# Softmax denominators folded into the attention value product, with the take and norm stages, the Pool start-up memsets and the constants reworked to match

A Trainium2 kernel in raw Bass, reviewed for correctness before it was run.

## The reference

~~~python
import numpy as np
import jax
import jax.numpy as jnp
def _softmax(x, axis=-1):
    return jax.nn.softmax(x, axis=axis)
def _gelu(x):
    return jax.nn.gelu(x, approximate=True)
def _silu(x):
    return jax.nn.silu(x)
def _sigmoid(x):
    return jax.nn.sigmoid(x)
def _layernorm(x, axis=-1, eps=1e-05):
    m = jnp.mean(x, axis=axis, keepdims=True)
    v = jnp.var(x, axis=axis, keepdims=True)
    return (x - m) / jnp.sqrt(v + eps)
def _scatter_add(tgt, idx, src, axis=0):
    return tgt.at[idx].add(src)
def _segment_sum(src, seg, n):
    return jax.ops.segment_sum(src, seg, n)
kernel_name = 'mk_prb_d1_jaxref_r8_28bbe6'
def setup_inputs(seed: int=0):
    np.random.seed(seed)
    _w = jnp.asarray
    def _L0_attn_setup():
        import jax, jax.numpy as jnp
        import numpy as np
        D_MODEL = 256
        NUM_HEADS = 16
        THETA = 10000.0
        def _rope(t, cos, sin):
            x_even = t[..., 0::2]
            x_odd = t[..., 1::2]
            rot = jnp.stack((-x_odd, x_even), axis=-1).reshape(t.shape)
            return t * cos + rot * sin
        key = jax.random.key(seed)
        ks = jax.random.split(key, 5)
        bs, S, d = (4, 256, D_MODEL)
        std = (2.0 / (d + d)) ** 0.5
        x = jax.random.normal(ks[0], (bs, S, d), dtype=jnp.float32)
        wq = jax.random.normal(ks[1], (d, d), dtype=jnp.float32) * std
        wk = jax.random.normal(ks[2], (d, d), dtype=jnp.float32) * std
        wv = jax.random.normal(ks[3], (d, d), dtype=jnp.float32) * std
        wo = jax.random.normal(ks[4], (d, d), dtype=jnp.float32) * std
        return {'x': x, 'wq': wq, 'wk': wk, 'wv': wv, 'wo': wo}
    _L0_attn_in = _L0_attn_setup()
    def _L0_ffn_setup():
        import jax, jax.numpy as jnp
        import numpy as np
        E, K, H, I = (64, 6, 256, 176)
        NS = 2
        IS = NS * I
        CAP = 32
        T_TOKENS = (1, 128)
        SCALE = 0.02
        def _moe_infer(x, gate_w, w_gate, w_up, w_down):
            T = x.shape[0]
            TK = T * K
            logits = x @ gate_w.T
            scores = jax.nn.softmax(logits, axis=-1)
            topk_w, topk_i = jax.lax.top_k(scores, K)
            flat_i = topk_i.reshape(-1)
            flat_w = topk_w.reshape(-1)
            token_ids = jnp.arange(TK, dtype=jnp.int32) // K
            order = jnp.argsort(flat_i)
            sorted_e = flat_i[order]
            counts = jnp.bincount(flat_i, length=E)
            starts = jnp.concatenate([jnp.zeros((1,), counts.dtype), jnp.cumsum(counts)[:-1]])
            pos_sorted = jnp.arange(TK) - starts[sorted_e]
            pos = jnp.zeros((TK,), jnp.int32).at[order].set(pos_sorted.astype(jnp.int32))
            valid = pos < CAP
            slot = jnp.where(valid, pos, CAP)
            buf = jnp.zeros((E, CAP + 1, H), x.dtype).at[flat_i, slot].set(x[token_ids])
            g = jnp.einsum('ech,ehi->eci', buf, w_gate)
            u = jnp.einsum('ech,ehi->eci', buf, w_up)
            y = jnp.einsum('eci,eih->ech', jax.nn.silu(g) * u, w_down)
            out_slots = y[flat_i, slot] * (flat_w * valid)[:, None]
            return out_slots.reshape(T, K, H).sum(axis=1)
        key = jax.random.key(seed)
        ks = jax.random.split(key, 8)
        f32 = jnp.float32
        return {'hidden_states': jax.random.normal(ks[0], (*T_TOKENS, H), f32), 'gate_w': jax.random.normal(ks[1], (E, H), f32) * SCALE, 'w_gate': jax.random.normal(ks[2], (E, H, I), f32) * SCALE, 'w_up': jax.random.normal(ks[3], (E, H, I), f32) * SCALE, 'w_down': jax.random.normal(ks[4], (E, I, H), f32) * SCALE, 'sw_gate': jax.random.normal(ks[5], (H, IS), f32) * SCALE, 'sw_up': jax.random.normal(ks[6], (H, IS), f32) * SCALE, 'sw_down': jax.random.normal(ks[7], (IS, H), f32) * SCALE}
    _L0_ffn_in = _L0_ffn_setup()
    _d = {'L0_attn_x': _L0_attn_in['x'], 'L0_attn_wq': _L0_attn_in['wq'], 'L0_attn_wk': _L0_attn_in['wk'], 'L0_attn_wv': _L0_attn_in['wv'], 'L0_attn_wo': _L0_attn_in['wo'], 'L0_ffn_gate_w': _L0_ffn_in['gate_w'], 'L0_ffn_w_gate': _L0_ffn_in['w_gate'], 'L0_ffn_w_up': _L0_ffn_in['w_up'], 'L0_ffn_w_down': _L0_ffn_in['w_down'], 'L0_ffn_sw_gate': _L0_ffn_in['sw_gate'], 'L0_ffn_sw_up': _L0_ffn_in['sw_up'], 'L0_ffn_sw_down': _L0_ffn_in['sw_down']}
    _x0 = _d['L0_attn_x']
    _d['L0_attn_x'] = jax.random.normal(jax.random.fold_in(jax.random.key(seed), 1), (4, 512, 256), dtype=_x0.dtype)
    del _x0
    return _d
def reference(L0_attn_x, L0_attn_wq, L0_attn_wk, L0_attn_wv, L0_attn_wo, L0_ffn_gate_w, L0_ffn_w_gate, L0_ffn_w_up, L0_ffn_w_down, L0_ffn_sw_gate, L0_ffn_sw_up, L0_ffn_sw_down):
    def _L0_attn_ref(x, wq, wk, wv, wo):
        import jax, jax.numpy as jnp
        import numpy as np
        D_MODEL = 256
        NUM_HEADS = 16
        THETA = 10000.0
        def _rope(t, cos, sin):
            x_even = t[..., 0::2]
            x_odd = t[..., 1::2]
            rot = jnp.stack((-x_odd, x_even), axis=-1).reshape(t.shape)
            return t * cos + rot * sin
        bs, S, d = x.shape
        H = NUM_HEADS
        dk = d // H
        q = (x @ wq.T).reshape(bs, S, H, dk).transpose(0, 2, 1, 3)
        k = (x @ wk.T).reshape(bs, S, H, dk).transpose(0, 2, 1, 3)
        v = (x @ wv.T).reshape(bs, S, H, dk).transpose(0, 2, 1, 3)
        half = dk // 2
        inv_freq = THETA ** (-2.0 * jnp.arange(half, dtype=jnp.float32) / dk)
        pos = jnp.arange(S, dtype=jnp.float32)
        ang = pos[:, None] * inv_freq[None, :]
        cos = jnp.repeat(jnp.cos(ang), 2, axis=-1)
        sin = jnp.repeat(jnp.sin(ang), 2, axis=-1)
        q = _rope(q, cos, sin)
        k = _rope(k, cos, sin)
        scale = 1.0 / jnp.sqrt(jnp.asarray(dk, dtype=x.dtype))
        attn = jnp.einsum('bhqd,bhkd->bhqk', q, k) * scale
        causal = jnp.tril(jnp.ones((S, S), dtype=bool))
        attn = jnp.where(causal, attn, -jnp.inf)
        probs = jax.nn.softmax(attn, axis=-1)
        out = jnp.einsum('bhqk,bhkd->bhqd', probs, v)
        out = out.transpose(0, 2, 1, 3).reshape(bs, S, d)
        return out @ wo.T
    def _L0_ffn_ref(hidden_states, gate_w, w_gate, w_up, w_down, sw_gate, sw_up, sw_down):
        import jax, jax.numpy as jnp
        import numpy as np
        E, K, H, I = (64, 6, 256, 176)
        NS = 2
        IS = NS * I
        CAP = 32
        T_TOKENS = (1, 128)
        SCALE = 0.02
        def _moe_infer(x, gate_w, w_gate, w_up, w_down):
            T = x.shape[0]
            TK = T * K
            logits = x @ gate_w.T
            scores = jax.nn.softmax(logits, axis=-1)
            topk_w, topk_i = jax.lax.top_k(scores, K)
            flat_i = topk_i.reshape(-1)
            flat_w = topk_w.reshape(-1)
            token_ids = jnp.arange(TK, dtype=jnp.int32) // K
            order = jnp.argsort(flat_i)
            sorted_e = flat_i[order]
            counts = jnp.bincount(flat_i, length=E)
            starts = jnp.concatenate([jnp.zeros((1,), counts.dtype), jnp.cumsum(counts)[:-1]])
            pos_sorted = jnp.arange(TK) - starts[sorted_e]
            pos = jnp.zeros((TK,), jnp.int32).at[order].set(pos_sorted.astype(jnp.int32))
            valid = pos < CAP
            slot = jnp.where(valid, pos, CAP)
            buf = jnp.zeros((E, CAP + 1, H), x.dtype).at[flat_i, slot].set(x[token_ids])
            g = jnp.einsum('ech,ehi->eci', buf, w_gate)
            u = jnp.einsum('ech,ehi->eci', buf, w_up)
            y = jnp.einsum('eci,eih->ech', jax.nn.silu(g) * u, w_down)
            out_slots = y[flat_i, slot] * (flat_w * valid)[:, None]
            return out_slots.reshape(T, K, H).sum(axis=1)
        orig_shape = hidden_states.shape
        x = hidden_states.reshape(-1, orig_shape[-1])
        y = _moe_infer(x, gate_w, w_gate, w_up, w_down).reshape(orig_shape)
        shared = jax.nn.silu(hidden_states @ sw_gate) * (hidden_states @ sw_up) @ sw_down
        return y + shared
    x = L0_attn_x
    xn = _layernorm(x, axis=-1)
    x = x + _L0_attn_ref(xn, L0_attn_wq, L0_attn_wk, L0_attn_wv, L0_attn_wo) + _L0_ffn_ref(xn, L0_ffn_gate_w, L0_ffn_w_gate, L0_ffn_w_up, L0_ffn_w_down, L0_ffn_sw_gate, L0_ffn_sw_up, L0_ffn_sw_down)
    return x
_drawn_inputs = setup_inputs
def setup_inputs(seed=0):
    import zlib
    import numpy as np
    out = dict(_drawn_inputs(seed))
    spreads = {}
    factors = {'L0_ffn_gate_w': 8.0,
     'L0_ffn_w_gate': 8.0,
     'L0_ffn_w_up': 8.0,
     'L0_ffn_w_down': 8.0,
     'L0_ffn_sw_gate': 2.924,
     'L0_ffn_sw_up': 2.894,
     'L0_ffn_sw_down': 2.888}
    for name, (base, spread) in spreads.items():
        noise = np.random.default_rng([zlib.crc32(name.encode()), seed]).standard_normal(out[name].shape)
        drawn = base * np.exp(spread * noise) if base else spread * noise
        out[name] = jnp.asarray(drawn.astype(out[name].dtype))
    for name, factor in factors.items():
        out[name] = (out[name] * factor).astype(out[name].dtype)
    return out
~~~

## The kernel before

This version passed the check below.

Parts that the change does not touch are left out, as marked.

~~~python
from contextlib import ExitStack
import concourse.bass as bass
from concourse import mybir
ALU = mybir.AluOpType
ACT = mybir.ActivationFunctionType
AX = mybir.AxisListType
F32 = mybir.dt.float32
BF16 = mybir.dt.bfloat16
U32 = mybir.dt.uint32
P = 128
B, S, D = 4, 512, 256
T = B * S
NC = T // P
CB = S // P
H, DK = 16, 16
HB = P // DK
E, TOPK, CAP, I = 64, 6, 32, 176
IH = I // 2
IS = 2 * I
EG = P // CAP
NG = E // EG
NU = B * 2
NA = 2 * NU
NT = 6
KQ = NT * DK
KM = KQ + 3
EPS = 1e-5
BIG = 3.0e38
SM = [(0, 128), (128, 128), (256, 96)]
NDV = 2 + 3 * EG
C_ID, C_COS, C_SIN, C_BASE, C_OWN, C_PERM, C_TRI, C_M1, C_M2, C_IDS, C_END = (
    0, 128, 640, 1152, 1216, 1220, 1348, 1476, 1604, 1732, 1764)
def score_fills():
    first = [(qc, h, n) for qc, n in ((0, 4), (1, 2), (2, 1), (3, 1)) for h in range(0, 4, n)]
    second = [(kc, h, n) for kc, n in ((0, 1), (1, 1), (2, 2), (3, 4)) for h in range(0, 4, n)]
    return first, second
FIRST, SECOND = score_fills()
NF = len(FIRST)
PT_OFF = [0, 4 * 512, 4 * (512 + 384), 4 * (512 + 384 + 256)]
PT_W = 4 * (512 + 384 + 256 + 128)
MAX_Q = ((0, 1, 2), (3, 4, 5), (6, 7, 8), (9, 10))
EXP_Q = ((), (0, 1, 2), (3, 4, 5, 6), (7, 8, 9, 10))
def schedule():
# ... lines 44 to 52 left out
    SUMS = [(12, 1), (12, 3)] + [(13, q) for q in range(4)] + [(14, 1), (14, 3)] + [(s, q) for s in (15, 16) for q in range(4)]
    PROJ_STEPS = (2, 4, 6, 7, 8, 9)
    for s in range(2, NA + 3):
# ... lines 56 to 62 left out
        if s % 4 == 1 and s < NA:
            fill.append(("V", s // 4))
        if 6 < s < NA - 1 and s % 4 != 2:
            fill.append(("sh", ((s - 3) // 4, (s - 3) % 4)))
        if s in (NA - 1, NA):
            fill += [("sh", (B - 1, m)) for m in ((0, 1) if s == NA - 1 else (2,))]
        if 6 <= s < NA + 2 and s % 4 == 2:
            fill += [("fin", s - 6 + i) for i in range(CB)]
        if s < NA + 2:
            for q in range(4):
                out.append(("att", (s, q)))
                if s >= 4 and s % 2 == 0:
                    out.append(("norm", ((s - 4) // 2, q)))
                if s == NA + 1:
                    out += [("norm", (NU - 1, q)), ("fsh", NC - CB + q), ("fin", NC - CB + q)]
                if (s, q) in SUMS:
                    c = SUMS.index((s, q))
                    out += [("comb", c)] + [("gather", c + CB)] * (c + CB < NC)
                if s == 3 and q == 1:
                    out.append(("qk", 2))
                out += experts[0][q:q + 1]
                if q >= 3:
                    out += experts[1][:1]
                    experts[1] = experts[1][1:]
        unit = (s - 3) // 2 if s >= 3 and s % 2 == 1 else NU
        if unit < NU - 1:
            out.append(("take", unit))
        if s < NA:
            out += fill[:1] + [("mT", s)]
            fill = fill[1:]
        while experts[1] or fill:
            out += experts[1][:1] + fill[:1]
            experts[1], fill = experts[1][1:], fill[1:]
        if s % 2 == 0 and 4 <= s and s // 2 + 1 < NU:
            out.append(("qk", s // 2 + 1))
        if s == 11:
            out += [("gather", i) for i in range(CB)]
# ... lines 100 to 103 left out
SCHED = schedule()
RING = {"wT": (1, "act"), "xT": (1, "act"), "lg": (1, "act"), "pos": (1, "dve"), "wperm": (1, "act"),
        "proj": (2, "dve"), "V": (2, "act"), "mT": (1, "act"), "xg": (1, "act"), "gu": (1, "dve"),
        "aT": (1, "act"), "dn": (1, "act"), "sh": (2, "dve"), "fsh": (1, "dve"), "fin": (1, "dve")}
EARLY_BANKS = 5
# ... lines 109 to 124 left out
FILL, EMPTIED, BANKS, BEFORE = ring_counts()
LAST_EARLY = FILL[("pos", 1)]
def program(nc, x, wq, wk, wv, wo, gate_w, w_gate, w_up, w_down, sw_gate, sw_up, sw_down, const, out):
    xn_rows = nc.dram_tensor("xn_rows", (T, D), F32, kind="Internal").ap()
    y_rows = nc.dram_tensor("y_rows", (1 + E * CAP, D), F32, kind="Internal").ap()
    parts_d = nc.dram_tensor("parts_d", (2, 2, 3, DK, HB, S), BF16, kind="Internal").ap()
    with ExitStack() as ctx:
        def sb(name, shape, dt=F32):
            return ctx.enter_context(nc.sbuf_tensor(name, shape, dt))
        def bank(name):
            return ctx.enter_context(nc.psum_tensor(name, [P, 512], F32))
        def sem(name):
            return ctx.enter_context(nc.semaphore(name))
        cst = sb("cst", [P, C_END])
        cstb = sb("cstb", [P, C_END - C_TRI], BF16)
        identb = sb("identb", [P, P], BF16)
        onesb = sb("onesb", [P, P], BF16)
        onehat = sb("onehat", [P, 2, 32])
        graw = sb("graw", [E, D])
        wT = sb("wT", [P, 4, 2, D])
        gT = sb("gT", [P, 2, E])
        swg = sb("swg", [P, 2, IS])
        swu = sb("swu", [P, 2, IS])
        swd = sb("swd", [P, 3, D])
        acc = sb("acc", [P, NC, D])
        xnT = sb("xnT", [P, 2, T])
        st6 = sb("st6", [P, B, CB, 6])
# ... lines 152 to 173 left out
        L = carve(NC * (E + 2)).rearrange("p (c e) -> p c e", c=NC)
# ... lines 175 to 214 left out
        rot1, rot2 = rots[:, 0, :, :], rots[:, 1, :, :]
        parts = sb("parts", [P, 2, 3, S], BF16)
        q6 = sb("q6", [P, 2, HB, S], BF16)
        k6 = sb("k6", [P, 2, HB, S], BF16)
        mx = sb("mx", [P, CB, 4])
        mres = sb("mres", [P, CB, 4])
        mp = sb("mp", [P, 2, CB, 3, 4], BF16)
        mrow = sb("mrow", [12, 2, S], BF16)
        denom = sb("denom", [P, S])
        wdn_flat = wdn[:, :, :, :, :].rearrange("p a e k d -> p (a e k d)")
        NGB = 4
        gb = [m[:, i * TOPK * D:(i + 1) * TOPK * D].rearrange("p (k d) -> p k d", k=TOPK)
              for m in (wdn_flat, wgu_mem) for i in range(NGB // 2)]
        ysum = wdn_flat[:, 2 * TOPK * D:(2 * TOPK + 1) * D]
        pmax = [bank(f"pmax{i}") for i in range(2)]
        psc = [bank(f"psc{i}") for i in range(2)]
        pO = bank("pO")
        pD = bank("pD")
        ring = [bank(f"ring{i}") for i in range(2)] + psc + [pO]
        id_in = sem("id_in"); c_in = sem("c_in"); w_in = sem("w_in"); sw_in = sem("sw_in")
        x_in = [sem(f"x_in{b}") for b in range(B)]
        xn_out = sem("xn_out")
        const_b = sem("const_b"); rsum_ready = sem("rsum_ready"); pool_set = sem("pool_set");
        var_ready = sem("var_ready"); std_ready = sem("std_ready")
        xn_ready = sem("xn_ready")
        ring_full = sem("ring_full"); act_emptied = sem("act_emptied"); dve_emptied = sem("dve_emptied")
        mask_ready = sem("mask_ready"); negtop_ready = sem("negtop_ready"); ex_ready = sem("ex_ready")
        cum_ready = sem("cum_ready"); onehot_ready = sem("onehot_ready"); onehot_used = sem("onehot_used"); taken = sem("taken")
        pos1_ready = sem("pos1_ready")
        weights_ready = sem("weights_ready"); got_ready = sem("got_ready")
# ... lines 245 to 262 left out
        def emptied(eng, stage, k=None):
            n = FILL[stage] + (RING[stage[0]][0] - 1 if k is None else k)
            engine, count = EMPTIED[n]
            eng.wait_ge(act_emptied if engine == "act" else dve_emptied, count)
        def filled(eng, stage, k=0):
            n = FILL[stage] + k
            eng.wait_ge(ring_full, n + 1)
            return ring[BANKS[n]]
        order = {}
        for kind, arg in SCHED:
            order[(kind, arg)] = sum(1 for k2, _ in order if k2 == kind)
        ident = cst[:, C_ID:C_ID + P]
        tri = cstb[:, 0:P]
        mask_qk = cstb[:, P:2 * P]
        mask_kq = cstb[:, 2 * P:3 * P]
        ids = cstb[:, 3 * P:3 * P + 2 * NC].rearrange("p (c t) -> p c t", t=2)
        cosT = cst[:, C_COS:C_COS + S]
        sinT = cst[:, C_SIN:C_SIN + S]
        x_v = x.rearrange("b (c p) d -> b p c d", p=P)
        xn_v = xn_rows.rearrange("(b c p) d -> b p c d", p=P, c=CB)
        out_v = out.rearrange("b (c p) d -> b c p d", p=P)
        def acc_count(c, kind):
            n = 0
            for k2, a2 in SCHED:
                if k2 in ("fin", "fsh", "comb"):
                    n += 1
                    if k2 == kind and a2 == c:
                        return n
        def split(engine, link, i):
# ... lines 292 to 301 left out
        def _(sp):
            sp.dma_start(acc[:, 0:CB, :], x_v[0]).then_inc(x_in[0], 16)
            sp.dma_start(cst[:, 0:C_COS], const[:, 0:C_COS]).then_inc(id_in, 16)
            for i, w in enumerate((wq, wk, wv, wo)):
                sp.dma_start(wraw[:, i, :, :], w.rearrange("(o p) d -> p o d", p=P)).then_inc(w_in, 16)
            sp.dma_start(graw[:, :], gate_w).then_inc(w_in, 16)
            sp.dma_start(cst[:, C_COS:C_END], const[:, C_COS:C_END]).then_inc(c_in, 16)
            for b in range(1, B):
                sp.dma_start(acc[:, CB * b:CB * b + CB, :], x_v[b]).then_inc(x_in[b], 16)
# ... lines 311 to 332 left out
            for kind, a in SCHED:
# ... lines 334 to 337 left out
                elif kind == "slots":
                    load_experts(0)
                    load_experts(1)
                    sp.wait_ge(pool_set, 1)
                    sp.dma_start(y_rows[0:1, :], zrow[:, :]).then_inc(z_out, 16)
                elif kind == "proj":
# ... lines 344 to 351 left out
                elif kind == "qk":
                    buf = a % 2
                    sp.wait_ge(parts_out, 6 * 16 * (a + 1))
                    if a >= 2:
                        sp.wait_ge(sc_full, NF * (2 * a - 2))
                    for t, src in enumerate((0, 0, 0, 1, 1, 2)):
                        sp.dma_start(q6[DK * t:DK * t + DK, buf, :, :], parts_d[buf, 0, src]
# ... lines 359 to 368 left out
                elif kind == "store":
                    sp.wait_ge(acc_done, max(acc_count(a, "fin"), acc_count(a, "comb")))
                    sp.dma_start(out_v[a // CB, a % CB], acc[:, a, :]).then_inc(out_done, 16)
            sp.wait_ge(out_done, 16 * NC)
        @block.gpsimd
        def _(pool):
            links = [0]
            def link(ins):
                links[0] += 1
                ins.then_inc(pool_chain, 1)
                pool.wait_ge(pool_chain, links[0])
            nc.gpsimd.memset(zrow[:, :], 0.0).then_inc(pool_set, 1)
            nc.gpsimd.memset(onesb[:, :], 1.0).then_inc(pool_set, 1)
            link(nc.gpsimd.memset(onehat[:, :, :], 0.0))
            for i in range(2):
                nc.gpsimd.memset(onehat[:, i, DK * i:DK * i + DK], 1.0).then_inc(pool_set, 1)
            emptied(pool, ("wT", 3))
            nc.gpsimd.memset(L[:, :, E:E + 2], BIG).then_inc(pool_set, 1)
            pool.wait_ge(pool_set, 5)
            nc.gpsimd.memset(k6[KQ:P, :, :, :], 1.0).then_inc(pool_set, 1)
            pool.wait_ge(pool_set, 6)
            nc.gpsimd.memset(cum[:, 0, :], 0.0).then_inc(pool_set, 1)
            def gather_tokens(G):
                if G >= 4:
                    emptied(pool, ("xg", G - 4))
                pool.indirect_dma_start(out=xg[:, G % 4, :], out_offset=None, in_=xn_rows,
                                        in_offset=bass.IndirectOffsetOnAxis(ap=toku[:, G:G + 1], axis=0)
                                        ).then_inc(xg_in[G % 4], 16)
            for kind, a in SCHED:
                if kind == "proj":
                    for i in range(1 if a == 0 else 2):
                        pool.wait_ge(rot_ready, 2 * a + i + 1)
                        if a >= 1 and i == 0:
                            pool.wait_ge(parts_out, 6 * 16 * a)
                        split(nc.gpsimd, link, i)
                elif kind == "weights":
                    pool.wait_ge(rsum_ready, 1)
                    rb = rsum[:, :].rearrange("p (c o) -> p c o", o=1).broadcast_to([P, NC, E])
                    link(nc.gpsimd.tensor_tensor(ex[:, :, :], ex[:, :, :], rb, ALU.mult))
# ... lines 408 to 414 left out
                    idb = ids.rearrange("p c (o t) -> p c o t", o=1).broadcast_to([P, NC, NG, 2])
                    pool.wait_ge(const_b, 2)
                    nc.gpsimd.tensor_copy(disp[:, :, :, 0:2], idb).then_inc(weights_ready, 1)
                elif kind == "disp":
                    pool.wait_ge(tok_ready, 1)
                    pool.wait_ge(onehot_used, 4)
                    for G in range(4):
                        gather_tokens(G)
                elif kind == "xT" and a == NC - 1:
                    pool.wait_ge(xn_out, 16 * B)
                    emptied(pool, (kind, a))
                    nc.gpsimd.memset(vhat[:, :, :, :], 0.0).then_inc(pool_set, 1)
                elif kind == "xg" and a + 4 < NG:
                    gather_tokens(a + 4)
                elif kind == "gather":
                    if a == 0:
                        pool.wait_ge(slots_ready, 1)
                        pool.wait_ge(z_out, 16)
                        for i in range(2):
                            pool.wait_ge(y_out[i], 16 * (NG // 2))
                    if a >= NGB:
                        pool.wait_ge(gb_used, a - NGB + 1)
                    for k in range(TOPK):
                        pool.indirect_dma_start(out=gb[a % NGB][:, k, :], out_offset=None, in_=y_rows,
# ... lines 439 to 442 left out
        def _(act):
            act.wait_ge(id_in, 16)
            nc.scalar.activation(identb[:, :], ident, ACT.Copy).then_inc(const_b, 1)
            tanhs = 0
            for kind, a in SCHED:
                if kind == "wT":
                    r = filled(act, (kind, a))
                    if a < 4:
                        nc.scalar.activation(wT[:, a, :, :].rearrange("p k d -> p (k d)"), r[:, :],
                                             ACT.Copy).then_inc(act_emptied, 1)
                    else:
                        nc.scalar.activation(gT[:, :, :].rearrange("p k e -> p (k e)"), r[:, 0:2 * E],
                                             ACT.Copy).then_inc(act_emptied, 1)
                elif kind == "xT":
                    if a == 0 or a == CB:
# ... lines 458 to 461 left out
                    nc.scalar.activation(xnT[:, :, P * a:P * a + P],
                                         r[:, 0:2 * P].rearrange("p (k t) -> p k t", k=2),
                                         ACT.Copy).then_inc(act_emptied, 1)
                elif kind == "lg":
                    r = filled(act, (kind, a))
                    nc.scalar.activation(L[:, a, 0:E], r[:, 0:E], ACT.Copy).then_inc(act_emptied, 1)
                elif kind == "route":
                    act.wait_ge(c_in, 16)
                    nc.scalar.activation(cstb[:, :], cst[:, C_TRI:C_END], ACT.Copy).then_inc(const_b, 1)
                    act.wait_ge(negtop_ready, 1)
                    emptied(act, ("lg", NC - 1))
                    for c in range(NC):
                        nc.scalar.activation(ex[:, c, :], L[:, c, 0:E], ACT.Exp, bias=negtop[:, c:c + 1],
                                             accum_out=exsum[:, c:c + 1]).then_inc(ex_ready, 1)
                elif kind == "V":
                    if a == 0:
                        act.wait_ge(pool_set, 8)
                    else:
                        act.wait_ge(pv_done, CB * 4 * a)
                    for i in range(2):
                        r = filled(act, (kind, a), i)[:, :].rearrange("p (c h2 e d) -> p c h2 e d", c=2, e=2, d=DK)
                        vv = vhat[:, 2 * i:2 * i + 2, :, :].rearrange("p c (h2 e) w -> p c h2 e w", e=2)
                        for cc in range(2):
                            for e in range(2):
                                last = nc.scalar.activation(vv[:, cc, :, e, DK * e:DK * e + DK],
                                                            r[:, cc, :, e, :], ACT.Copy)
                        last.then_inc(act_emptied, 1)
                elif kind == "take":
                    b, blk = a // 2, a % 2
                    act.wait_ge(pv_done, CB * (2 * a + 2))
                    if b >= 1 and blk == 0:
                        emptied(act, ("fin", CB * b - 1))
                    if a >= 1:
                        act.wait_ge(norm_done, CB * a)
                    nc.scalar.activation(denom[:, :], pD[:, :], ACT.Copy)
                    nc.scalar.activation(aT[:, blk, :], pO[:, :], ACT.Copy).then_inc(taken, 1)
                elif kind == "mT":
                    if a >= 2:
                        act.wait_ge(m_in[a % 2], 48 * (a // 2))
                    r = filled(act, (kind, a))
                    nc.scalar.activation(mrow[:, a % 2, :], r[:, :].bitcast(BF16)[0:12, 0:S],
                                         ACT.Copy).then_inc(act_emptied, 1)
                    emptied(act, (kind, a))
                    for t in range(3):
                        act.dma_start(q6[KQ + t:KQ + t + 1, a // 2 % 2, a % 2::2, :],
                                      mrow[4 * t:4 * t + 4, a % 2, :]).then_inc(m_in[a % 2], 16)
                elif kind == "att" and 1 <= a[0] <= NA:
                    g = a[0] - 1
                    for i in EXP_Q[a[1]]:
                        kc, h0, n = SECOND[i]
                        act.wait_ge(sc_full, NF * g + i + 1)
                        if g >= 1:
                            act.wait_ge(pv_done, CB * (g - 1) + kc + 1)
                        w = S - P * kc
                        o = PT_OFF[kc] + h0 * w
                        nc.scalar.activation(probs[:, o:o + n * w], psc[(NF * g + i) % 2][:, 0:n * w],
                                             ACT.Exp, scale=DK ** -0.5).then_inc(exp_done, 1)
                elif kind == "xg":
                    r = filled(act, (kind, a))
                    if a >= 2:
                        emptied(act, ("gu", a - 2))
                    nc.scalar.activation(xgT[:, a % 2, :, :].rearrange("p k t -> p (k t)"), r[:, 0:2 * P],
                                         ACT.Copy).then_inc(act_emptied, 1)
                elif kind == "gu":
                    r = filled(act, (kind, a))
                    if a >= 1:
                        emptied(act, ("gu", a - 1))
                    nc.scalar.activation(th[:, :], r[:, 0:I], ACT.Tanh, scale=0.5).then_inc(tanh_ready, 1)
                elif kind == "aT":
                    r = filled(act, (kind, a))
                    nc.scalar.activation(hxT[:, :, :].rearrange("p k t -> p (k t)"), r[0:IH, 0:2 * P],
                                         ACT.Copy).then_inc(act_emptied, 1)
                elif kind == "wperm":
                    r = filled(act, (kind, a))
                    nc.scalar.activation(wslot[:, :], r[:, 0:NG], ACT.Copy).then_inc(act_emptied, 1)
                elif kind == "dn":
                    r = filled(act, (kind, a))
# ... lines 539 to 542 left out
                    nc.scalar.activation(ys[:, a % 2, :], r[:, 0:D], ACT.Copy,
                                         scale=wslot[:, a:a + 1]).then_inc(act_emptied, 1)
                elif kind == "sh":
                    m0, mw = SM[a[1]]
# ... lines 547 to 550 left out
                    last_sh = (kind, a)
                    nc.scalar.activation(tsh[0:mw, :], r[0:mw, :], ACT.Tanh, scale=0.5).then_inc(tsh_ready, 1)
        @block.vector
        def _(dve):
# ... lines 555 to 559 left out
            def variances(b):
# ... lines 561 to 566 left out
                link(last)
                nc.vector.tensor_scalar(vareps[:, b, :], mv[:, b, :, 1], EPS, None, ALU.add).then_inc(var_ready, 1)
            shs = 0
            for kind, a in SCHED:
                if kind == "ln":
                    bs = slice(0, 1) if a == 0 else slice(1, B)
                    for b in range(bs.start, bs.stop):
                        variances(b)
                    dve.wait_ge(std_ready, 1 if a == 0 else 2)
                    link(nc.vector.reciprocal(rstd[:, bs, :], std[:, bs, :]))
                    link(nc.vector.tensor_tensor(newton[:, bs, :], vareps[:, bs, :], rstd[:, bs, :], ALU.mult))
                    link(nc.vector.tensor_tensor(newton[:, bs, :], newton[:, bs, :], rstd[:, bs, :], ALU.mult))
                    link(nc.vector.tensor_scalar(newton[:, bs, :], newton[:, bs, :], -0.5, 1.5, ALU.mult, ALU.add))
                    link(nc.vector.tensor_tensor(rstd[:, bs, :], rstd[:, bs, :], newton[:, bs, :], ALU.mult))
                    for c in range(CB * bs.start, CB * bs.stop):
                        nc.vector.tensor_scalar(xn[:, c, :], acc[:, c, :], mv[:, c // CB, c % CB, 0:1],
                                                rstd[:, c // CB, c % CB:c % CB + 1], ALU.subtract, ALU.mult
                                                ).then_inc(xn_ready, 1)
                elif kind == "route":
                    emptied(dve, ("lg", NC - 1))
                    dve.wait_ge(pool_set, 7)
                    for c in range(NC):
                        last = nc.vector.max(top8[:, c, :], L[:, c, :])
                    link(last)
                    nc.vector.tensor_scalar(negtop[:, :], top8[:, :, 2], -1.0, None, ALU.mult).then_inc(negtop_ready, 1)
                    for c in range(NC):
                        last = nc.vector.match_replace(Lrep[:, c, :], top8[:, c, :], L[:, c, :], -BIG)
                    link(last)
                    nc.vector.tensor_tensor(mask[:, :, :], L[:, :, 0:E], Lrep[:, :, 0:E], ALU.is_gt
                                            ).then_inc(mask_ready, 1)
# ... lines 597 to 601 left out
                elif kind == "pos":
# ... lines 603 to 611 left out
                    nc.vector.scalar_tensor_tensor(pos1[:, cs, :], r, 1.0, valid[:, cs, :],
                                                   ALU.add, ALU.mult).then_inc(dve_emptied, 1)
                    emptied(dve, (kind, a))
                    dve.sem_inc(pos1_ready, 1)
                    link(nc.vector.tensor_tensor(key[:, cs, :], key[:, cs, :], valid[:, cs, :], ALU.mult))
                elif kind == "weights":
                    dve.wait_ge(ex_ready, NC)
                    nc.vector.reciprocal(rsum[:, :], exsum[:, :]).then_inc(rsum_ready, 1)
                elif kind == "hot":
                    if a >= 1:
# ... lines 622 to 626 left out
                elif kind == "disp":
# ... lines 628 to 635 left out
                    link(nc.vector.tensor_tensor(w3[:, :, :], w3[:, :, :], own, ALU.mult))
                    nc.vector.tensor_reduce(wgot[:, :], w3[:, :, :], AX.X, ALU.add).then_inc(tok_ready, 1)
                elif kind == "slots":
                    for c in range(NC):
# ... lines 640 to 642 left out
                elif kind == "proj":
                    if a == 0:
                        dve.wait_ge(c_in, 16)
                    for i in range(2):
# ... lines 647 to 652 left out
                        emptied(dve, (kind, a), i)
                        nc.vector.tensor_tensor(rot2[:, i, :], rot2[:, i, :], sinT, ALU.mult).then_inc(rot_ready, 1)
                    if a == 0:
                        dve.wait_ge(rot_ready, 2)
                        split(nc.vector, link, 1)
                elif kind == "att" and a[0] < NA:
                    g, q = a
                    for i in MAX_Q[q]:
                        qc, h0, n = FIRST[i]
                        w = P * (qc + 1)
                        dve.wait_ge(max_full, NF * g + i + 1)
                        r = pmax[(NF * g + i) % 2][:, 0:n * w].rearrange("p (h w) -> p h w", h=n)
                        nc.vector.tensor_reduce(mx[:, qc, h0:h0 + n], r, AX.X, ALU.max).then_inc(max_emptied, 1)
                    if q < 3:
                        continue
                    dve.wait_ge(max_emptied, NF * (g + 1))
                    if g >= 2:
                        emptied(dve, ("mT", g - 2))
# ... lines 671 to 687 left out
                elif kind == "sh":
# ... lines 689 to 695 left out
                    emptied(dve, (kind, a), 0)
                    if b >= 1 and m == 0:
                        emptied(dve, ("fin", CB * b - 1))
                    r = filled(dve, (kind, a), 1)
                    nc.vector.scalar_tensor_tensor(hT[0:mw, m, :], gsh[0:mw, :], 0.5, r[0:mw, :],
                                                   ALU.mult, ALU.mult).then_inc(dve_emptied, 1)
                    emptied(dve, (kind, a), 1)
                elif kind == "norm":
                    u, q = a
                    qs = slice(P * q, P * q + P)
                    o, d = (aT[:, u % 2, qs], denom[:, qs]) if u < NU - 1 else (pO[:, qs], pD[:, qs])
                    if u == NU - 1:
                        dve.wait_ge(pv_done, CB * (NA - 1) + q + 1)
                    elif q == 0:
                        dve.wait_ge(taken, u + 1)
                    link(nc.vector.reciprocal(denom[:, qs], d))
                    nc.vector.tensor_tensor(aT[:, u % 2, qs], o, denom[:, qs], ALU.mult).then_inc(norm_done, 1)
                elif kind in ("fin", "fsh"):
                    r = filled(dve, (kind, a))
                    dve.wait_ge(xn_ready, NC)
                    link(nc.vector.tensor_tensor(acc[:, a, :], acc[:, a, :], r[:, 0:D], ALU.add))
                    dve.sem_inc(dve_emptied, 1)
                    dve.sem_inc(acc_done, 1)
                elif kind == "comb":
                    dve.wait_ge(gb_in[a % NGB], TOPK * 16 * (a // NGB + 1))
                    nc.vector.tensor_reduce(ysum[:, :], gb[a % NGB].rearrange("p k d -> p d k"), AX.X,
                                            ALU.add).then_inc(gb_used, 1)
                    dve.wait_ge(gb_used, a + 1)
                    link(nc.vector.tensor_tensor(acc[:, a, :], acc[:, a, :], ysum[:, :], ALU.add))
                    dve.sem_inc(acc_done, 1)
        @block.tensor
        def _(pe):
            def wait_emptied(n):
                engine, count = EMPTIED[n]
                pe.wait_ge(act_emptied if engine == "act" else dve_emptied, count)
            def claim(stage, k=0):
                n = FILL[stage] + k
# ... lines 733 to 749 left out
            def scores_for_exp(g, i):
# ... lines 751 to 753 left out
                if f >= 2:
                    pe.wait_ge(exp_done, f - 1)
                w = S - P * kc
                for j in range(n):
                    h = 2 * (h0 + j) + hg
                    o = psc[f % 2][:, w * j:w * j + w]
                    nc.tensor.matmul(o, k6[0:KM, u % 2, h, P * kc:P * kc + P], q6[0:KM, u % 2, h, P * kc:S],
                                     start=True, stop=False)
                    last = nc.tensor.matmul(o[:, 0:P], identb[:, :], mask_kq, start=False, stop=True)
                last.then_inc(sc_full, 1)
            def values_begin(g):
                u = g // 2
                emptied(pe, ("V", u // 2))
                if g % 2 == 0 and u >= 1:
                    pe.wait_ge(taken, u)
            def values(g, kc, which):
                u, hg = g // 2, g % 2
                w = S - P * kc
                for n in which:
                    j = n % 4
                    if n == 0:
                        pe.wait_ge(exp_done, NF * g + max(i for i in range(NF) if SECOND[i][0] == kc) + 1)
                    v = vhat[:, kc, HB * (u % 2) + 2 * j + hg, :] if n < 4 else onehat[:, hg, :]
                    dst = pO if n < 4 else pD
                    o = PT_OFF[kc] + w * j
                    last = nc.tensor.matmul(dst[32 * j:32 * j + 32, P * kc:S], v, probs[:, o:o + w],
                                            start=(hg == 0 and kc == 0), stop=(hg == 1 and kc == CB - 1),
                                            skip_group_check=True)
                    if n == 7:
                        last.then_inc(pv_done, 1)
            pe.wait_ge(id_in, 16)
            pe.wait_ge(w_in, 5 * 16)
            for kind, a in SCHED:
                if kind == "wT":
                    r = claim((kind, a))
                    for k in range(2):
                        if a == 4:
                            last = nc.tensor.transpose(r[:, E * k:E * k + E], graw[:, k::2], ident[0:E, 0:E])
                            continue
                        for o in range(2):
# ... lines 794 to 809 left out
                elif kind == "pos":
                    r = claim((kind, a))
                    pe.wait_ge(const_b, 2)
                    pe.wait_ge(pool_set, 2)
                    pe.wait_ge(cum_ready, NC - 1)
                    for c in range(8 * a, 8 * a + 8):
# ... lines 816 to 860 left out
                                                    start=(k == 0), stop=(k == 1))
                        last.then_inc(ring_full, 1)
                elif kind == "att":
                    g, q = a
                    if q == 0 and g < NA:
                        pe.wait_ge(qk_in[g // 2 % 2], 9 * 16 * (g // 4 + 1))
                    if q == 1 and 1 <= g <= NA:
                        pe.wait_ge(m_in[(g - 1) % 2], 48 * ((g - 1) // 2 + 1))
                        if g == 1:
                            pe.wait_ge(pool_set, 6)
                            for n in range(EARLY_BANKS):
                                wait_emptied(LAST_EARLY - n)
                    if q == 0 and g >= 2:
                        values_begin(g - 2)
                    for i in range(4):
                        if i < len(MAX_Q[q]) and g < NA:
                            scores_for_max(g, MAX_Q[q][i])
                        if g >= 2:
                            values(g - 2, q, (2 * i, 2 * i + 1))
                        if i < len(EXP_Q[q]) and 1 <= g <= NA:
                            scores_for_exp(g - 1, EXP_Q[q][i])
                elif kind == "mT":
                    r = claim((kind, a))
                    pe.wait_ge(mp_ready, a + 1)
                    for qc in range(CB):
                        last = nc.tensor.transpose(r[:, :].bitcast(BF16)[0:12, P * qc:P * qc + P],
                                                   mp[:, a % 2, qc, :, :].rearrange("p t h -> p (t h)"), identb[:, :])
                    last.then_inc(ring_full, 1)
# ... lines 889 to 921 left out
                elif kind in ("fin", "fsh"):
# ... lines 923 to 925 left out
                    if kind == "fin":
                        pe.wait_ge(norm_done, CB * (2 * b + 1) + (CB if b < B - 1 else cq + 1))
                        products += [(aT[:, blk, P * cq:P * cq + P], wT[:, 3, blk, :]) for blk in range(2)]
                    if kind == "fsh" or b < B - 1:
# ... lines 930 to 934 left out
def constants(np):
    f = np.float32
    c = np.zeros((P, C_END), f)
    c[:, C_ID:C_ID + P] = np.eye(P, dtype=f)
    inv = f(10000.0) ** (f(-2.0) * np.arange(DK // 2, dtype=f) / f(DK))
    ang = (np.arange(S, dtype=f)[:, None] * inv[None, :].astype(f)).astype(f)
    row = (np.arange(P) % DK) // 2
    sign = np.where(np.arange(P) % 2 == 0, f(-1), f(1))
    c[:, C_COS:C_COS + S] = np.cos(ang).T[row]
    c[:, C_SIN:C_SIN + S] = np.sin(ang).T[row] * sign[:, None]
    c[:, C_BASE:C_BASE + E] = (CAP * np.arange(E) + 1)[None, :]
    p = np.arange(P)
    c[:, C_OWN:C_OWN + EG] = p[:, None] % EG == np.arange(EG)[None, :]
    c[p, C_PERM + p % EG * CAP + p // EG] = 1
    c[:, C_TRI:C_TRI + P] = p[:, None] < p[None, :]
    c[:, C_M1:C_M1 + P] = np.where(p[None, :] > p[:, None], f(-1e30), f(0))
    c[:, C_M2:C_M2 + P] = np.where(p[:, None] > p[None, :], f(-1e30), f(0))
    c[:, C_IDS:C_IDS + 2 * NC:2] = np.arange(NC)[None, :]
    c[:, C_IDS + 1:C_IDS + 2 * NC:2] = p[:, None]
    return c
_INS = ["L0_attn_x", "L0_attn_wq", "L0_attn_wk", "L0_attn_wv", "L0_attn_wo", "L0_ffn_gate_w", "L0_ffn_w_gate",
        "L0_ffn_w_up", "L0_ffn_w_down", "L0_ffn_sw_gate", "L0_ffn_sw_up", "L0_ffn_sw_down"]
def kernel(**inputs):
# ... lines 958 to 962 left out
    for name in _INS + ["const"]:
        a = constants(_np) if name == "const" else _np.ascontiguousarray(inputs[name])
        arrays[f"in_{name}"] = a
        args.append(nc.dram_tensor(f"in_{name}", a.shape, F32, kind="ExternalInput").ap())
    out = nc.dram_tensor("out0", (B, S, D), F32, kind="ExternalOutput").ap()
# ... lines 968 to 971 left out
~~~

## The change

The separate denominator matmuls with `onehat` are dropped. The unused 16 columns of each head's 32-column `vhat` block are filled with ones, so one matmul yields both the numerators and the softmax sum, and the PE issues half as many value matmuls. Even and odd heads now use separate banks, `pv[0]` and `pv[1]`. ScalarE takes the first with half masks, and VectorE merges the second, swaps 16-row halves with `stream_shuffle` and normalises. The take stage moves earlier, and the `pool_set` counts are renumbered after the `onehat` memsets go.

~~~diff
--- before.py
+++ after.py
@@ -27,10 +27,10 @@
 EPS = 1e-5
 BIG = 3.0e38
 SM = [(0, 128), (128, 128), (256, 96)]
 NDV = 2 + 3 * EG
-C_ID, C_COS, C_SIN, C_BASE, C_OWN, C_PERM, C_TRI, C_M1, C_M2, C_IDS, C_END = (
-    0, 128, 640, 1152, 1216, 1220, 1348, 1476, 1604, 1732, 1764)
+C_ID, C_COS, C_SIN, C_BASE, C_OWN, C_HALF, C_PERM, C_TRI, C_M1, C_M2, C_IDS, C_END = (
+    0, 128, 640, 1152, 1216, 1220, 1222, 1350, 1478, 1606, 1734, 1766)
 def score_fills():
     first = [(qc, h, n) for qc, n in ((0, 4), (1, 2), (2, 1), (3, 1)) for h in range(0, 4, n)]
     second = [(kc, h, n) for kc, n in ((0, 1), (1, 1), (2, 2), (3, 4)) for h in range(0, 4, n)]
     return first, second
@@ -70,8 +70,10 @@
             fill += [("fin", s - 6 + i) for i in range(CB)]
         if s < NA + 2:
             for q in range(4):
                 out.append(("att", (s, q)))
+                if s >= 3 and s % 2 == 1 and s < NA and q == 0:
+                    out.append(("take", (s - 3) // 2))
                 if s >= 4 and s % 2 == 0:
                     out.append(("norm", ((s - 4) // 2, q)))
                 if s == NA + 1:
                     out += [("norm", (NU - 1, q)), ("fsh", NC - CB + q), ("fin", NC - CB + q)]
@@ -83,11 +85,10 @@
                 out += experts[0][q:q + 1]
                 if q >= 3:
                     out += experts[1][:1]
                     experts[1] = experts[1][1:]
-        unit = (s - 3) // 2 if s >= 3 and s % 2 == 1 else NU
-        if unit < NU - 1:
-            out.append(("take", unit))
+        if s == NA:
+            out.append(("take", NU - 1))
         if s < NA:
             out += fill[:1] + [("mT", s)]
             fill = fill[1:]
         while experts[1] or fill:
@@ -138,9 +139,8 @@
         cst = sb("cst", [P, C_END])
         cstb = sb("cstb", [P, C_END - C_TRI], BF16)
         identb = sb("identb", [P, P], BF16)
         onesb = sb("onesb", [P, P], BF16)
-        onehat = sb("onehat", [P, 2, 32])
         graw = sb("graw", [E, D])
         wT = sb("wT", [P, 4, 2, D])
         gT = sb("gT", [P, 2, E])
         swg = sb("swg", [P, 2, IS])
@@ -220,18 +220,19 @@
         mres = sb("mres", [P, CB, 4])
         mp = sb("mp", [P, 2, CB, 3, 4], BF16)
         mrow = sb("mrow", [12, 2, S], BF16)
         denom = sb("denom", [P, S])
+        swapped = sb("swapped", [P, P])
         wdn_flat = wdn[:, :, :, :, :].rearrange("p a e k d -> p (a e k d)")
         NGB = 4
         gb = [m[:, i * TOPK * D:(i + 1) * TOPK * D].rearrange("p (k d) -> p k d", k=TOPK)
               for m in (wdn_flat, wgu_mem) for i in range(NGB // 2)]
         ysum = wdn_flat[:, 2 * TOPK * D:(2 * TOPK + 1) * D]
         pmax = [bank(f"pmax{i}") for i in range(2)]
         psc = [bank(f"psc{i}") for i in range(2)]
-        pO = bank("pO")
-        pD = bank("pD")
-        ring = [bank(f"ring{i}") for i in range(2)] + psc + [pO]
+        pv = [bank(f"pv{i}") for i in range(2)]
+        pD = pv[1]
+        ring = [bank(f"ring{i}") for i in range(2)] + psc + pv[0:1]
         id_in = sem("id_in"); c_in = sem("c_in"); w_in = sem("w_in"); sw_in = sem("sw_in")
         x_in = [sem(f"x_in{b}") for b in range(B)]
         xn_out = sem("xn_out")
         const_b = sem("const_b"); rsum_ready = sem("rsum_ready"); pool_set = sem("pool_set");
@@ -276,8 +277,9 @@
         mask_qk = cstb[:, P:2 * P]
         mask_kq = cstb[:, 2 * P:3 * P]
         ids = cstb[:, 3 * P:3 * P + 2 * NC].rearrange("p (c t) -> p c t", t=2)
         cosT = cst[:, C_COS:C_COS + S]
+        low, high = cst[:, C_HALF:C_HALF + 1], cst[:, C_HALF + 1:C_HALF + 2]
         sinT = cst[:, C_SIN:C_SIN + S]
         x_v = x.rearrange("b (c p) d -> b p c d", p=P)
         xn_v = xn_rows.rearrange("(b c p) d -> b p c d", p=P, c=CB)
         out_v = out.rearrange("b (c p) d -> b c p d", p=P)
@@ -378,16 +380,12 @@
                 ins.then_inc(pool_chain, 1)
                 pool.wait_ge(pool_chain, links[0])
             nc.gpsimd.memset(zrow[:, :], 0.0).then_inc(pool_set, 1)
             nc.gpsimd.memset(onesb[:, :], 1.0).then_inc(pool_set, 1)
-            link(nc.gpsimd.memset(onehat[:, :, :], 0.0))
-            for i in range(2):
-                nc.gpsimd.memset(onehat[:, i, DK * i:DK * i + DK], 1.0).then_inc(pool_set, 1)
-            emptied(pool, ("wT", 3))
             nc.gpsimd.memset(L[:, :, E:E + 2], BIG).then_inc(pool_set, 1)
-            pool.wait_ge(pool_set, 5)
+            pool.wait_ge(pool_set, 3)
             nc.gpsimd.memset(k6[KQ:P, :, :, :], 1.0).then_inc(pool_set, 1)
-            pool.wait_ge(pool_set, 6)
+            pool.wait_ge(pool_set, 4)
             nc.gpsimd.memset(cum[:, 0, :], 0.0).then_inc(pool_set, 1)
             def gather_tokens(G):
                 if G >= 4:
                     emptied(pool, ("xg", G - 4))
@@ -422,9 +420,9 @@
                         gather_tokens(G)
                 elif kind == "xT" and a == NC - 1:
                     pool.wait_ge(xn_out, 16 * B)
                     emptied(pool, (kind, a))
-                    nc.gpsimd.memset(vhat[:, :, :, :], 0.0).then_inc(pool_set, 1)
+                    nc.gpsimd.memset(vhat[:, :, :, :], 1.0).then_inc(pool_set, 1)
                 elif kind == "xg" and a + 4 < NG:
                     gather_tokens(a + 4)
                 elif kind == "gather":
                     if a == 0:
@@ -474,9 +472,9 @@
                         nc.scalar.activation(ex[:, c, :], L[:, c, 0:E], ACT.Exp, bias=negtop[:, c:c + 1],
                                              accum_out=exsum[:, c:c + 1]).then_inc(ex_ready, 1)
                 elif kind == "V":
                     if a == 0:
-                        act.wait_ge(pool_set, 8)
+                        act.wait_ge(pool_set, 6)
                     else:
                         act.wait_ge(pv_done, CB * 4 * a)
                     for i in range(2):
                         r = filled(act, (kind, a), i)[:, :].rearrange("p (c h2 e d) -> p c h2 e d", c=2, e=2, d=DK)
@@ -487,15 +485,15 @@
                                                             r[:, cc, :, e, :], ACT.Copy)
                         last.then_inc(act_emptied, 1)
                 elif kind == "take":
                     b, blk = a // 2, a % 2
-                    act.wait_ge(pv_done, CB * (2 * a + 2))
+                    act.wait_ge(pv_done, CB * (2 * a + 1))
                     if b >= 1 and blk == 0:
                         emptied(act, ("fin", CB * b - 1))
                     if a >= 1:
                         act.wait_ge(norm_done, CB * a)
-                    nc.scalar.activation(denom[:, :], pD[:, :], ACT.Copy)
-                    nc.scalar.activation(aT[:, blk, :], pO[:, :], ACT.Copy).then_inc(taken, 1)
+                    nc.scalar.activation(denom[:, :], pv[0][:, :], ACT.Copy, scale=high)
+                    nc.scalar.activation(aT[:, blk, :], pv[0][:, :], ACT.Copy, scale=low).then_inc(taken, 1)
                 elif kind == "mT":
                     if a >= 2:
                         act.wait_ge(m_in[a % 2], 48 * (a // 2))
                     r = filled(act, (kind, a))
@@ -583,9 +581,9 @@
                                                 rstd[:, c // CB, c % CB:c % CB + 1], ALU.subtract, ALU.mult
                                                 ).then_inc(xn_ready, 1)
                 elif kind == "route":
                     emptied(dve, ("lg", NC - 1))
-                    dve.wait_ge(pool_set, 7)
+                    dve.wait_ge(pool_set, 5)
                     for c in range(NC):
                         last = nc.vector.max(top8[:, c, :], L[:, c, :])
                     link(last)
                     nc.vector.tensor_scalar(negtop[:, :], top8[:, :, 2], -1.0, None, ALU.mult).then_inc(negtop_ready, 1)
@@ -702,15 +700,23 @@
                     emptied(dve, (kind, a), 1)
                 elif kind == "norm":
                     u, q = a
                     qs = slice(P * q, P * q + P)
-                    o, d = (aT[:, u % 2, qs], denom[:, qs]) if u < NU - 1 else (pO[:, qs], pD[:, qs])
                     if u == NU - 1:
                         dve.wait_ge(pv_done, CB * (NA - 1) + q + 1)
                     elif q == 0:
+                        dve.wait_ge(pv_done, CB * (2 * u + 2))
+                    if q == 0:
                         dve.wait_ge(taken, u + 1)
-                    link(nc.vector.reciprocal(denom[:, qs], d))
-                    nc.vector.tensor_tensor(aT[:, u % 2, qs], o, denom[:, qs], ALU.mult).then_inc(norm_done, 1)
+                    link(nc.vector.scalar_tensor_tensor(denom[:, qs], pv[1][:, qs], low, denom[:, qs],
+                                                        ALU.mult, ALU.add))
+                    link(nc.vector.stream_shuffle(swapped[:, :], denom[:, qs], [j ^ DK for j in range(32)]))
+                    nc.vector.scalar_tensor_tensor(aT[:, u % 2, qs], pv[1][:, qs], high, aT[:, u % 2, qs],
+                                                   ALU.mult, ALU.add)
+                    link(nc.vector.reciprocal(swapped[:, :], swapped[:, :]))
+                    nc.vector.tensor_tensor(aT[:, u % 2, qs], aT[:, u % 2, qs], swapped[:, :], ALU.mult
+                                            ).then_inc(norm_done, 1)
+                    dve.wait_ge(norm_done, CB * u + q + 1)
                 elif kind in ("fin", "fsh"):
                     r = filled(dve, (kind, a))
                     dve.wait_ge(xn_ready, NC)
                     link(nc.vector.tensor_tensor(acc[:, a, :], acc[:, a, :], r[:, 0:D], ALU.add))
@@ -761,27 +767,25 @@
                                      start=True, stop=False)
                     last = nc.tensor.matmul(o[:, 0:P], identb[:, :], mask_kq, start=False, stop=True)
                 last.then_inc(sc_full, 1)
             def values_begin(g):
-                u = g // 2
+                u, hg = g // 2, g % 2
                 emptied(pe, ("V", u // 2))
-                if g % 2 == 0 and u >= 1:
+                if u >= 1 and hg == 0:
                     pe.wait_ge(taken, u)
-            def values(g, kc, which):
+                elif u >= 1:
+                    pe.wait_ge(norm_done, CB * u)
+            def values(g, kc, j):
                 u, hg = g // 2, g % 2
                 w = S - P * kc
-                for n in which:
-                    j = n % 4
-                    if n == 0:
-                        pe.wait_ge(exp_done, NF * g + max(i for i in range(NF) if SECOND[i][0] == kc) + 1)
-                    v = vhat[:, kc, HB * (u % 2) + 2 * j + hg, :] if n < 4 else onehat[:, hg, :]
-                    dst = pO if n < 4 else pD
-                    o = PT_OFF[kc] + w * j
-                    last = nc.tensor.matmul(dst[32 * j:32 * j + 32, P * kc:S], v, probs[:, o:o + w],
-                                            start=(hg == 0 and kc == 0), stop=(hg == 1 and kc == CB - 1),
-                                            skip_group_check=True)
-                    if n == 7:
-                        last.then_inc(pv_done, 1)
+                if j == 0:
+                    pe.wait_ge(exp_done, NF * g + max(i for i in range(NF) if SECOND[i][0] == kc) + 1)
+                o = PT_OFF[kc] + w * j
+                last = nc.tensor.matmul(pv[hg][32 * j:32 * j + 32, P * kc:S],
+                                        vhat[:, kc, HB * (u % 2) + 2 * j + hg, :], probs[:, o:o + w],
+                                        start=(kc == 0), stop=(kc == CB - 1), skip_group_check=True)
+                if j == 3:
+                    last.then_inc(pv_done, 1)
             pe.wait_ge(id_in, 16)
             pe.wait_ge(w_in, 5 * 16)
             for kind, a in SCHED:
                 if kind == "wT":
@@ -866,18 +870,18 @@
                         pe.wait_ge(qk_in[g // 2 % 2], 9 * 16 * (g // 4 + 1))
                     if q == 1 and 1 <= g <= NA:
                         pe.wait_ge(m_in[(g - 1) % 2], 48 * ((g - 1) // 2 + 1))
                         if g == 1:
-                            pe.wait_ge(pool_set, 6)
+                            pe.wait_ge(pool_set, 4)
                             for n in range(EARLY_BANKS):
                                 wait_emptied(LAST_EARLY - n)
                     if q == 0 and g >= 2:
                         values_begin(g - 2)
                     for i in range(4):
                         if i < len(MAX_Q[q]) and g < NA:
                             scores_for_max(g, MAX_Q[q][i])
                         if g >= 2:
-                            values(g - 2, q, (2 * i, 2 * i + 1))
+                            values(g - 2, q, i)
                         if i < len(EXP_Q[q]) and 1 <= g <= NA:
                             scores_for_exp(g - 1, EXP_Q[q][i])
                 elif kind == "mT":
                     r = claim((kind, a))
@@ -944,8 +948,10 @@
     c[:, C_SIN:C_SIN + S] = np.sin(ang).T[row] * sign[:, None]
     c[:, C_BASE:C_BASE + E] = (CAP * np.arange(E) + 1)[None, :]
     p = np.arange(P)
     c[:, C_OWN:C_OWN + EG] = p[:, None] % EG == np.arange(EG)[None, :]
+    c[:, C_HALF] = p % 32 < DK
+    c[:, C_HALF + 1] = p % 32 >= DK
     c[p, C_PERM + p % EG * CAP + p // EG] = 1
     c[:, C_TRI:C_TRI + P] = p[:, None] < p[None, :]
     c[:, C_M1:C_M1 + P] = np.where(p[None, :] > p[:, None], f(-1e30), f(0))
     c[:, C_M2:C_M2 + P] = np.where(p[:, None] > p[None, :], f(-1e30), f(0))
~~~

## The check

The check is the build for the chip, then a run in the instruction-level simulator with its race detector on. The run must end, and the outputs must be finite and agree with the reference within bounds. The ways it can end:

A. it passes
B. a data race: two accesses to the same memory (SBUF, PSUM or DRAM) that nothing orders, a PSUM bank conflict among them
C. a semaphore race: a wait that different increments can meet, or an increment or clear that is not ordered with a wait and can change what the wait sees
D. deadlock or hang: instructions wait on each other for ever, whether the build finds the cycle, the simulator stops, or the run times out
E. NaN or inf turns up in an output or on the way
F. wrong values: finite, but they differ from the reference by more than the check allows
G. a read of memory that was never written or still holds another tile's data, or an access out of bounds
H. the build refuses the kernel: no space, an operand or instruction that the hardware rules do not allow, or a check of the builder such as low-precision accumulation
I. the chip stops the program with an error

## The review, before the run

**Layout.** For hg=0 a quadrant of `pv[0]` holds numerators in rows 0-15 and sums in rows 16-31; for hg=1 `pv[1]` holds the reverse. `take` leaves the even sums in the high rows of `denom` and the even numerators in the low rows of `aT`. `norm` adds `pv[1]*low` and `pv[1]*high`. The shuffle `j ^ DK` then puts each sum beside its own numerator. This is correct, and the masks multiply finite values only.

**Accumulation.** `start=(kc == 0)` covers all 512 columns of each 32-row quadrant. By the Trainium skill's "PSUM — Partial Sum Buffer", a start clears the bank within the written quadrants only, so the four `j` groups do not disturb each other.

**`pv[0]`.** Take `a` waits for `pv_done` of `CB * (2a + 1)`, which means g=2a is finished. The next even group waits for `taken >= u`. Safe.

**`pv[1]`.** `norm` waits for `CB * (2u + 2)`, and the next odd group waits for `norm_done >= CB * u`. For the last unit, the PE's `fin` waits for each quarter's `norm_done` before `att` issues the next `kc`. The early ring uses only `pv[0]`. Safe.

**`denom`, `aT`, `swapped`.**
- Take `a` waits for `norm_done >= CB * a`, and for `fin` when blk=0. Fins 3, 7 and 11 come in steps 6, 10 and 14; takes 2, 4 and 6 come in steps 7, 11 and 15.
- Reuse of `swapped` is held by `dve.wait_ge(norm_done, CB * u + q + 1)`.
- The unlinked `aT` update precedes the linked reciprocal on the same engine.

**Deadlock.** Units 0-6 are taken in steps 3, 5, ..., 15 and unit 7 at the end of step 16. Every new wait points at earlier `SCHED` work.

**Counts.** `pv_done` still rises once per (g, kc), now at `j == 3`. `pool_set` becomes zrow 1, onesb 2, L 3, k6 4, cum 5, vhat 6. The visible waits 1, 2, 3, 4, 5 and 6 agree.

**Constants.** `C_HALF` takes 1220-1221, and the later offsets all shift by 2. ACT and DVE both wait for `c_in` before use.

**Operands.** Each `scalar_tensor_tensor` has one PSUM tensor input. A `[P,1]` scale on Copy is already used by `dn`. `stream_shuffle` is new in `norm`, but a within-quadrant permutation suits it. SBUF grows by about 260 bytes per partition.

**Least trusted: the Pool preamble.** The edit deletes the `onehat` memsets and also `emptied(pool, ("wT", 3))`, which stood directly before `memset(L[:, :, E:E + 2], BIG)`. That wait held Pool until ACT had drained the last transpose of `wraw`. It has nothing to do with `onehat`, which had its own allocation.

`L` is not its own tensor: `L = carve(...)`. `wraw` is missing from the plain allocations beside `graw` and `wT`, so it is probably a view of shared storage too. The vhat memset has the same shape: it waits for `xn_out` and `emptied(pool, (kind, a))` before overwriting storage that appears to be shared with `xn`. The natural reading is that `L` lies over `wraw`, and no change to the carving appears in the diff.

Without the wait, Pool writes the `L` padding at the very start. Meanwhile SP's four `wraw` DMAs (`w_in`) are in flight and the PE has yet to read them. The remaining Pool waits are on `pool_set` alone, so nothing orders these accesses. The `cum` memset also loses this protection if `cum` is carved. The later `lg` copies cover only columns 0:E, so they would not repair lost BIG padding. The doubt is that the carving itself is not visible, and the wait may have been stale.

Chances: A 0.33, B 0.54, C 0.02, D 0.02, E 0.01, F 0.03, G 0.01, H 0.04, I 0.00.

Forecast: B.

## The result

The version failed with a data race.

~~~text
RaceCondition: Single-core race (core 0)
WRITE(wgu_mem) without proper synchronization with prior op WRITE(wgu_mem) which is Pool instruction #7, but this WRITE is only synchronized with Pool instructions through #4. The current op is SDMA packets on HWDGE queue of SP (qSPDynamicHW) engines 0,1,2,3,4,5,6,7,8,9,10,11,12,13,14,15 (#2 on engine 0).
Prior Instruction I-375 :  PL Memset out=[dt.float32@wgu_mem_set+64:[[5632, 128], [66, 16], [1, 2]]] mode=Const constant=2137108966  update:S[pool_set]++1
Current Instruction I-54 :  SP DMACopy out=[dt.float32@wgu_mem_set:[[5632, 128], [256, 2], [1, 256]]] in=[dt.float32@in_L0_attn_wq_set:[[256, 128], [32768, 2], [1, 256]]] queue=qSPDynamicHW mode=Copy oob_is_err=True cce_op=AluOpType.bypass single_packet=False ant_dge_precooked=True  update:S[w_in]+=16
~~~

## The repair

A later version passed the same check. Against the failing version:

~~~diff
--- before.py
+++ after.py
@@ -375,18 +375,19 @@
         @block.gpsimd
         def _(pool):
             links = [0]
             def link(ins):
                 links[0] += 1
                 ins.then_inc(pool_chain, 1)
                 pool.wait_ge(pool_chain, links[0])
             nc.gpsimd.memset(zrow[:, :], 0.0).then_inc(pool_set, 1)
             nc.gpsimd.memset(onesb[:, :], 1.0).then_inc(pool_set, 1)
+            emptied(pool, ("wT", 3))
             nc.gpsimd.memset(L[:, :, E:E + 2], BIG).then_inc(pool_set, 1)
             pool.wait_ge(pool_set, 3)
             nc.gpsimd.memset(k6[KQ:P, :, :, :], 1.0).then_inc(pool_set, 1)
             pool.wait_ge(pool_set, 4)
             nc.gpsimd.memset(cum[:, 0, :], 0.0).then_inc(pool_set, 1)
             def gather_tokens(G):
                 if G >= 4:
                     emptied(pool, ("xg", G - 4))
                 pool.indirect_dma_start(out=xg[:, G % 4, :], out_offset=None, in_=xn_rows,
~~~

## Why

**The fault.** Besides renumbering two `pool_set` waits, the edit to the Pool preamble removed four lines. Three of them dealt with `onehat`. The fourth, `emptied(pool, ("wT", 3))`, guarded the memset that follows it, which stayed:

`nc.gpsimd.memset(L[:, :, E:E + 2], BIG).then_inc(pool_set, 1)`

**The message proves the overlap.** The Pool memset writes `wgu_mem_set+64:[[5632, 128], [66, 16], [1, 2]]`. With E=64 and NC=16, start 64, step 66, count 16 and width 2 are exactly `L[:, :, E:E + 2]` with `L` at offset 0 of `wgu_mem`. The constant 2137108966 is the fp32 bit pattern of 3.0e38, which is `BIG`.

The SP DMA writes `wgu_mem_set:[[5632, 128], [256, 2], [1, 256]]` from `in_L0_attn_wq_set`. That is `wraw[:, 0, :, :]`, elements 0 to 511 of the same row. The padding pairs sit at 64+66c. Those for c = 0 to 6 (64 to 460) lie inside the wq slab. If the other three slabs follow without gaps, c = 7 to 14 fall in wk and c = 15 in wv.

**The order of events.** After the change Pool runs the `zrow` memset, the `onesb` memset and then the `L` memset with no wait in between. SP issues its `wraw` DMAs with no wait before them either. Neither side waits for the other, so the two writes to `wgu_mem` are unordered. In the simulated run the memset came first, and the checker stopped at the wq DMA.

**Why the old wait was enough.** For `wT`, `RING` gives one fill drained by ACT, so `emptied(pool, ("wT", 3))` waits for ACT's copy of the transposes of `wraw[:, 3]`. That copy follows the PE transposes, and the PE starts with `pe.wait_ge(w_in, 5 * 16)`. So all four `wraw` loads have landed and been read before Pool overwrites any of them. `wT` 4 reads `graw`, so 3 is the right index.

**The repair.** It puts back the single line `emptied(pool, ("wT", 3))`, after the `onesb` memset and before the `L` memset. This is a cure, because it restores the true order of load, transpose, drain, memset, for the later reads as well as for the reported pair of writes. No printed `wT` step waits for `pool_set`, so no cycle with Pool's own counts shows. The later version passed.

**What is unrelated.** The repair touches nothing else. The shared `vhat` columns, the `pv` banks, the earlier `take`, the new `norm` with `stream_shuffle`, the `C_HALF` constants and the renumbered `pool_set` waits all stand unchanged in the passing version.

**Not settled.** The message names one race. Whether the `cum` memset, also moved earlier, would have raced is not shown, nor is how the tool arrives at "through #4".

## On a chip

Yes, it can do harm on a chip: the Trainium skill's "Trainium Architecture — The Big Picture" calls unsynchronised access to the same memory a real hazard, because the engines run independently. By the code, if the DMA lands last the BIG padding becomes weight values, and no printed line rewrites it before `nc.vector.max(top8[:, c, :], L[:, c, :])`, so `top8` could hold up to eight logits and routing could mark up to eight experts per token instead of six. If the memset lands between the load and the transposes, 3.0e38 enters the projection weights; neither outcome was run.

## The review in hindsight

The review forecast B and named the line. The deciding step was to ask what each deleted line guarded: "It has nothing to do with `onehat`, which had its own allocation." From there it read `L = carve(...)` as shared storage and took the surviving memset as the thing left unprotected. It also named the DMAs on the other side, and the message confirms that pairing.

The overlap of `L` and `wraw` was inferred, since the carving is left out, and the review said so. One more argument was available in the printed code: a wait on `("wT", 3)`, the last transpose to read `wraw` and not the `graw` one at 4, is best explained by a Pool write after it that lands on `wraw`. That would have weakened the "stale wait" doubt and supported a firmer chance than 0.54. No other real flaw shows; the parts it called safe passed unchanged after the repair.

## What to carry to other kernels

When an edit deletes a block of instructions, check each wait inside it for what comes after it, not for what stood before it: a wait guards every later instruction on that engine. If a surviving instruction writes a view of carved or shared storage, list the other views of those bytes and find the line that orders them. The stage a wait names, such as `("wT", 3)`, is a clue to the buffer it protects.
